# Routed expert MLP chain with residuals, built from split-precision matrix products

A Trainium2 kernel in raw Bass, and a series of changes to it. Each change is traced through the code, then its result is given.

The kernel handles four batches. The first is unrolled and the other three run in a `Fori(1, B)` loop on each engine, with 24 hidden chunks (`CH`) per batch. The sync queue loads weight pieces into three `raw` slots, the scalar engine copies nearly every chunk to a high part, and the vector engine subtracts to get the low part, after which the tensor engine adds three products per operand pair. Gate and up results alternate between two banks each (`bank_a`, `bank_b`). The activated product passes through the two tiles of `hid` into the down products, while routing, biases, LoRA operands and the later layers are fitted between chunks. Counting semaphores such as `split_lo`, `a_ready`, `hid_ready` and `down_done` order all of it, and their targets come from helpers such as `splits_done` and `hiddens_before`.

## The inputs

The reference program's inputs, by name, type and shape:

~~~text
x: float32 [4, 512, 256]
cond_8: float32 [4, 8]
L0_cond_skill_gate: float32 [8, 256, 1024]
L0_cond_skill_up: float32 [8, 256, 1024]
L0_cond_skill_down: float32 [8, 1024, 256]
L0_cond_shared_gate: float32 [256, 1024]
L0_cond_shared_up: float32 [256, 1024]
L0_cond_shared_down: float32 [1024, 256]
L1_cond_W_up: float32 [8, 512, 256]
L1_cond_b_up: float32 [8, 512]
L1_cond_W_gate: float32 [8, 512, 256]
L1_cond_b_gate: float32 [8, 512]
L1_cond_W_down: float32 [8, 256, 512]
L1_cond_b_down: float32 [8, 256]
L2_cond_weight: float32 [8, 256, 256]
L2_cond_mask: float32 [256, 256]
L2_cond_bias: float32 [256]
L3_cond_W_base: float32 [256, 256]
L3_cond_b_base: float32 [256]
L3_cond_As: float32 [8, 16, 256]
L3_cond_Bs: float32 [8, 256, 16]
~~~

## The kernel

This version passes the check below. Parts that the changes do not touch are left out, as marked.

~~~python
import numpy as np
import concourse.bass as bass
from concourse import mybir
from contextlib import ExitStack
F32 = mybir.dt.float32
F32R = mybir.dt.float32r
I32 = mybir.dt.int32
U32 = mybir.dt.uint32
ALU = mybir.AluOpType
ACT = mybir.ActivationFunctionType
AX = mybir.AxisListType
P = 128
B, S, D = 4, 512, 256
E = 8
I0 = 1024
H1 = 512
R = 16
KD = D // P
NQ = S // P
MLP_CHUNKS = I0 // P
CH = 3 * MLP_CHUNKS
C1 = H1 // P
PIECES = CH // 2
RAW_SLOTS = 3
W_SLOTS = 4
KIND = 2 * 3
SCALE = 1.0 / 12
LORA_SCALE = 32.0 / R
PICK = 5 + E
HALF = S // 2
PREP_AT = {2: ("route",), 3: ("x", 1), 4: ("x", 2), 5: ("x", 3), 6: ("turn",), 8: ("bias",), 9: ("rows",)}
PREPS = [("x", 0)] + [PREP_AT[i] for i in sorted(PREP_AT)]
# ... lines 33 to 36 left out
OUT_AT = 8
C_AT = 11
A_FROM = 9
A_SPLIT_AT = A_FROM + E + 2
CA_AT = CH - 1
XSUM_AT = 14
TURN_AT = 15
SPLIT_AHEAD = 2
WARM = (6, 2)
def first(b):
    return isinstance(b, int) and b == 0
def hiddens_before(b):
    return 0 if first(b) else b * (CH + C1) - C1
def splits_done(b, i):
    return b * (CH - 2) + i + 1
def highs_done(b, i):
    return splits_done(b, i) - 2
def tails_before(b):
    return b * 3 - 1 + len(PREPS) if not first(b) else len(PREPS)
def hidden_of(b, i):
    return i + (0 if first(b) or i <= L1_AFTER else C1)
def turned(i):
    c, odd = divmod(i - TURN_AT, 2)
    return c if 0 <= c < C1 and not odd else None
ROUTE_STEPS = 13
A_STEPS = E + 3
def product_of(b, what):
    return ("out", "c", "ca").index(what) + 1 - first(b)
def half_slot(m):
    return slice(None), (m % 4) // 2, slice((m % 2) * HALF, (m % 2 + 1) * HALF)
def last_of_slot(m):
    return m - 3 if m >= 4 else m // 2 - 1
def raw_slot(p):
    return (p - 1) % RAW_SLOTS if p else RAW_SLOTS - 1
def raw_uses(b, p):
    s = raw_slot(p)
    per = sum(raw_slot(q) == s for q in range(1, PIECES))
    return per * b + sum(raw_slot(q) == s for q in range(1, p + 1))
def build(nc, t):
    ctx = ExitStack()
    with ctx:
        def sb(name, shape, dt=F32):
            return ctx.enter_context(nc.sbuf_tensor(name, shape, dt))
        def sem(name):
            return ctx.enter_context(nc.semaphore(name))
# ... lines 82 to 133 left out
        ident = sb("ident", [P, P])
        ones = sb("ones", [B, P])
        expand = sb("expand", [E, P])
        logits = sb("logits", [B, E])
# ... lines 138 to 144 left out
        top_p = sb("top_p", [B, 8])
        arg_p = sb("arg_p", [B, 8], U32)
        pick = sb("pick", [B, PICK])
        wsum = sb("wsum", [B, 1])
        wrec = sb("wrec", [B, 1])
        wnorm = sb("wnorm", [B, 2])
        wpart = sb("wpart", [B, 2])
        warm = hid[:, 0, 0:P]
        pick_diag = sb("pick_diag", [B, B, PICK])
        picks = sb("picks", [P, B, PICK])
        chosen = sb("chosen", [1, B * 3], I32)
        cond_t = sb("cond_t", [E, B])
        y_lora = sb("y_lora", [P, B])
        bias1_raw = sb("bias1_raw", [P, 2 * C1 + KD])
        bias1 = sb("bias1", [P, 2 * C1 + KD])
        spare = sb("spare", [P, 3])
        mine = sb("mine", [P, PICK])
        bank_a = [ctx.enter_context(nc.psum_tensor(f"bank_a{n}", [P, S], F32)) for n in range(2)]
        bank_b = [ctx.enter_context(nc.psum_tensor(f"bank_b{n}", [P, S], F32)) for n in range(2)]
        out0 = ctx.enter_context(nc.psum_tensor("out0", [P, KD, S], F32))
        tail = ctx.enter_context(nc.psum_tensor("tail", [P, KD, S], F32))
        raw_in = [sem(f"raw_in{s}") for s in range(RAW_SLOTS)]
        first_in = [sem(f"first_in{c}") for c in range(2)]
        first_down_in = [sem(f"first_down_in{c}") for c in range(2)]
        x0_in = [sem(f"x0_in{k}") for k in range(KD)]
        x_in = [None] + [sem(f"x_in{b}") for b in range(1, B)]
        cond_in = sem("cond_in")
        w2_in = sem("w2_in")
        turn_in = sem("turn_in")
        l3_in = sem("l3_in")
        w1_in = sem("w1_in")
# ... lines 176 to 178 left out
        const_pool = sem("const_pool")
        const_dve = sem("const_dve")
        route_step = sem("route_step")
        exp_done = sem("exp_done")
        chosen_ready = sem("chosen_ready")
        prep_step = sem("prep_step")
        split_hi = sem("split_hi")
        split_lo = sem("split_lo")
        a_ready = sem("a_ready")
        b_ready = sem("b_ready")
# ... lines 189 to 191 left out
        hid_lo_ready = sem("hid_lo_ready")
        down_done = sem("down_done")
        turn_f = sem("turn_f")
        turn_hi = sem("turn_hi")
# ... lines 196 to 226 left out
        block = ctx.enter_context(nc.Block())
        def wait(eng, semaphore, value):
            if not (isinstance(value, int) and value <= 0):
                eng.wait_ge(semaphore, value)
        def batch_cols(b):
            return bass.ds(b * S, S)
        def split_slots(i):
            if i < 2:
                return res_hi[:, i], res_lo[:, i]
            s = (i - 2) % W_SLOTS
            return w_hi[:, s], w_lo[:, s]
        @block.sync
        def _(sp):
            def load_piece(p, after, gate, up, down):
                s, c = raw_slot(p), (2 * p) % MLP_CHUNKS
                if after is not None:
                    sp.wait_ge(split_lo, after)
                cols = slice(c * P, (c + 2) * P)
                for n, w in ((0, gate), (2, up)):
                    sp.dma_start(raw[:, s, n:n + 2, :],
                                 w.rearrange("(k p) i -> p k i", p=P)[:, :, cols]).then_inc(raw_in[s], 16)
                for c2 in range(2):
                    sp.dma_start(raw[:, s, 4:6, c2 * P:(c2 + 1) * P],
                                 down[(c + c2) * P:(c + c2 + 1) * P, :]
                                 .rearrange("p (j d) -> p j d", j=KD)).then_inc(raw_in[s], 16)
            shared = [t["L0_cond_shared_" + n] for n in ("gate", "up", "down")]
            skill = [t["L0_cond_skill_" + n] for n in ("gate", "up", "down")]
            def expert_pieces(b, n, between={}):
                e = sp.value_load(chosen[0:1, bass.ds(b * 3 + n, 1)], min_val=0, max_val=E - 1)
                rows = [w[bass.ds(e, 1)].rearrange("a r c -> (a r) c") for w in skill]
                for p in range(4 * (n + 1), 4 * (n + 2)):
                    if p % 4 in between:
                        between[p % 4]()
                    load_piece(p, splits_done(b, 2 * (p - RAW_SLOTS) + 1), *rows)
            def load_l1(e, raw1, name):
                w = t["L1_cond_" + name][bass.ds(e, 1)].rearrange("a (n j) (k q i) -> q j (a k) n i", j=32, q=4, i=32)
                for q in range(4):
                    sp.dma_start(raw1[32 * q:32 * (q + 1)].rearrange("j k (n i) -> j k n i", i=32), w[q])\
                        .then_inc(w1_in, 16)
            l1_weights = ((raw_gate1, "W_gate"), (raw_down1, "W_down"), (raw_up1, "W_up"))
            x_rows = t["x"].rearrange("b (p q) d -> b p q d", q=NQ)
            for k in range(KD):
                cols = slice(k * P, (k + 1) * P)
                sp.dma_start(x_nat[:, 0, :, cols], x_rows[0][:, :, cols]).then_inc(x0_in[k], 16)
            for c in range(2):
                cols = slice(c * P, (c + 1) * P)
                if c == 1:
                    for n, w in ((0, shared[0]), (2, shared[1])):
                        sp.dma_start(raw[:, raw_slot(0), n:n + 2, cols],
                                     w.rearrange("(k p) i -> p k i", p=P)[:, :, cols]).then_inc(first_in[c], 16)
                sp.dma_start(raw[:, raw_slot(0), 4:6, cols], shared[2][cols, :].rearrange("p (j d) -> p j d", j=KD))\
                  .then_inc(first_down_in[c], 16)
            load_piece(1, None, *shared)
            load_piece(2, None, *shared)
            for b in range(1, B):
                sp.dma_start(x_nat[:, b], x_rows[b]).then_inc(x_in[b], 16)
            load_piece(3, splits_done(0, 1), *shared)
            sp.wait_ge(chosen_ready, 1)
            expert_pieces(0, 0)
            free = ((tail_ready, PREPS.index(("turn",)) + 1),
                    (tail_free, PREPS.index(("bias",)) + 1),
                    (l3_lo, 1))
            def load_first_l1(n):
                sp.wait_ge(*free[n])
                load_l1(sp.value_load(chosen[0:1, 2:3], min_val=0, max_val=E - 1), *l1_weights[n])
            expert_pieces(0, 1, {0: lambda: load_first_l1(0), 1: lambda: load_first_l1(1), 2: lambda: load_first_l1(2)})
            with sp.Fori(1, B) as b:
                for p in range(1, 4):
                    last = max(q for q in range(1, PIECES) if raw_slot(q) == raw_slot(p))
                    load_piece(p, splits_done(b - 1, 2 * last + 1), *shared)
                sp.wait_ge(turn_f, 3 * C1 * b)
                e = sp.value_load(chosen[0:1, bass.ds(b * 3 + 2, 1)], min_val=0, max_val=E - 1)
                for raw1, name in l1_weights:
                    load_l1(e, raw1, name)
                expert_pieces(b, 0)
                expert_pieces(b, 1)
            for h in range(2):
                sp.wait_ge(out_ready, 2 * (B - 1) + 1 + 2 * h)
                sp.dma_start(t["out"][B - 1].rearrange("(p q) d -> p q d", q=NQ)[:, 2 * h:2 * h + 2],
                             out_sb[:, 2 * h:2 * h + 2, :]).then_inc(last_stored, 16)
            sp.wait_ge(last_stored, 32)
        @block.gpsimd
        def _(pool):
            pool.dma_start(logits[:, :], t["cond_8"]).then_inc(cond_in, 16)
            nc.gpsimd.memset(ident[:, :], 0.0).then_inc(const_pool, 1)
            nc.gpsimd.memset(expand[:, :], 1.0).then_inc(const_pool, 1)
            pool.wait_ge(const_pool, 2)
            nc.gpsimd.affine_select(out=ident[:, :], in_=ident[:, :], compare_op=ALU.not_equal, fill=1.0, base=0,
                                    pattern=[[-1, P]], channel_multiplier=1).then_inc(const_pool, 1)
            nc.gpsimd.affine_select(out=expand[:, :], in_=expand[:, :], compare_op=ALU.is_ge, fill=0.0, base=0,
                                    pattern=[[1, P]], channel_multiplier=-R).then_inc(const_pool, 1)
            pool.wait_ge(const_pool, 4)
            nc.gpsimd.affine_select(out=expand[:, :], in_=expand[:, :], compare_op=ALU.is_ge, fill=0.0, base=R - 1,
                                    pattern=[[-1, P]], channel_multiplier=R).then_inc(const_pool, 1)
            pool.wait_ge(split_lo, 2)
            pool.dma_start(base_nat, t["L3_cond_W_base"].rearrange("(k p) d -> p k d", p=P)).then_inc(turn_in, 16)
            for k in range(KD):
                pool.dma_start(b3_nat[:, k], t["L3_cond_Bs"][:, k * P:(k + 1) * P, :].rearrange("e o r -> o e r"))\
                    .then_inc(turn_in, 16)
            pool.dma_start(a3, t["L3_cond_As"].rearrange("e r c -> (e r) c")).then_inc(l3_in, 16)
            row = lambda name: t[name].rearrange("(a n) -> a n", a=1)
            pool.dma_start(bias3_b[:, :], row("L3_cond_b_base").broadcast_to([B, D])).then_inc(rows_moved, 16)
            pool.dma_start(bias2_rows, row("L2_cond_bias").broadcast_to([P, D])).then_inc(l3_in, 16)
            pool.dma_start(bias2[:, :], t["L2_cond_bias"].rearrange("(k p) -> p k", p=P),
                           allow_slow_non_contiguous=True).then_inc(l3_in, 16)
            pool.dma_start(mask_nat[:, :].rearrange("p (k d) -> p k d", k=KD),
                           t["L2_cond_mask"].rearrange("(k p) d -> p k d", p=P)).then_inc(w2_in, 16)
            pool.wait_ge(tail_ready, PREPS.index(("x", B - 1)) + 1)
            for k in range(KD):
                pool.dma_start(w2_raw[:, :, k * D:(k + 1) * D],
                               t["L2_cond_weight"][:, k * P:(k + 1) * P, :].rearrange("g p d -> p g d")).then_inc(w2_in, 16)
            def load_biases(b):
                e = pool.value_load(chosen[0:1, bass.ds(b * 3 + 2, 1)], min_val=0, max_val=E - 1)
                for n, name in enumerate(("b_up", "b_gate", "b_down")):
                    width = KD if n == 2 else C1
                    pool.dma_start(bias1_raw[:, n * C1:n * C1 + width], t["L1_cond_" + name][bass.ds(e, 1)]
                                   .rearrange("a (c p) -> p (a c)", p=P), allow_slow_non_contiguous=True)\
                        .then_inc(bias1_in, 16)
            def store(b):
                pool.wait_ge(out_ready, 2 * (b + 1))
                pool.dma_start(t["out"][bass.ds(b, 1)].rearrange("a (p q) d -> p (a q) d", q=NQ),
                               out_sb[:, :, :]).then_inc(rows_moved, 16)
            pool.wait_ge(chosen_ready, 1)
            load_biases(0)
            with pool.Fori(1, B) as b:
                store(b - 1)
                pool.wait_ge(bias1_staged, b)
                load_biases(b)
            pool.wait_ge(rows_moved, 16 * B)
        @block.scalar
        def _(act):
            def split(b, i):
                p = i // 2
                act.wait_ge(raw_in[raw_slot(p)], 64 * raw_uses(b, p))
                if i - W_SLOTS >= 2:
                    wait(act, down_done, hiddens_before(b) + hidden_of(b, i - W_SLOTS) + 1)
                elif not first(b):
                    last = max(c for c in range(CH) if c >= 2 and (c - i) % W_SLOTS == 0)
                    act.wait_ge(down_done, hiddens_before(b) - CH + last + 1)
                nc.scalar.activation(split_slots(i)[0], raw[:, raw_slot(p), :, (i % 2) * P:(i % 2 + 1) * P],
                                     ACT.Copy).then_inc(split_hi, 1)
            def activate(b, n, func, bias=None):
                act.wait_ge(a_ready, hiddens_before(b) + n + 1)
                wait(act, hid_lo_ready, hiddens_before(b) + n - 1)
                kw = {} if bias is None else {"bias": bias}
                nc.scalar.activation(hid[:, n % 2], bank_a[n % 2][:, :], func, **kw).then_inc(act_ready, 1)
            def hidden_hi(b, n):
                act.wait_ge(hid_ready, hiddens_before(b) + n + 1)
                wait(act, down_done, hiddens_before(b) + n - 1)
                nc.scalar.activation(hid_hi[:, n % 2], hid[:, n % 2], ACT.Copy).then_inc(hid_hi_ready, 1)
            def prep_hi(what):
                if what[0] == "x":
                    act.wait_ge(tail_ready, PREPS.index(what) + 1)
                    for k in range(KD):
                        nc.scalar.activation(x_hi[:, k, batch_cols(what[1])], tail[:, k, :], ACT.Copy)\
                            .then_inc(x_hi_ready, 1)
                if what[0] == "bias":
                    act.wait_ge(l3_in, 48)
                    nc.scalar.activation(a3_hi[:, :], a3, ACT.Copy).then_inc(l3_hi, 1)
                    act.wait_ge(l3_f, 1)
                    nc.scalar.activation(b3_y_hi[:, :], b3_y, ACT.Copy).then_inc(l3_hi, 1)
            def turn_chunk_hi(b, c):
                act.wait_ge(turn_f, 3 * (C1 * b + c + 1))
                nc.scalar.activation(w1_hi[:, c].rearrange("p n m -> p (n m)"), turned_w, ACT.Copy).then_inc(turn_hi, 1)
            def l1_chunks(b, n0):
                for c in range(C1):
                    if c == 0:
                        act.wait_ge(bias1_staged, b)
                    activate(b, n0 + c, ACT.Silu, bias1[:, c:c + 1])
                    hidden_hi(b, n0 + c)
            def weights_split_hi(hi, whole, ready):
                act.wait_ge(*ready)
                nc.scalar.activation(hi[:, :], whole, ACT.Copy).then_inc(weights_hi, 1)
            def residual_hi(b, stage):
                for k in range(KD):
                    act.wait_ge(xs_ready, 4 * (b - 1) + 2 * stage + k + 1)
                    nc.scalar.activation(xs_hi[:, k], xs[:, k], ACT.Copy).then_inc(xs_hi_ready, 1)
            def second_half_highs(stage):
                for k in range(KD):
                    act.wait_ge(end_f, KD * (2 * stage + 1) + k + 1)
                    nc.scalar.activation(xs_hi[:, k, HALF:S], xs[:, k, HALF:S], ACT.Copy).then_inc(end_half1, 1)
            def last_l1():
                act.wait_ge(bias1_staged, B)
                nc.scalar.activation(spare[:, 0:1], bias1[:, 0:1], ACT.Silu)
                for m in range(2 * C1):
                    slot = half_slot(m)
                    act.wait_ge(a_ready, hiddens_before(B) + m + 1)
                    act.wait_ge(hid_lo_ready, hiddens_before(B) + last_of_slot(m))
                    nc.scalar.activation(hid[slot], bank_a[m % 2][:, 0:HALF], ACT.Silu,
                                         bias=bias1[:, m % C1:m % C1 + 1]).then_inc(act_ready, 1)
                    if m == 1:
                        second_half_highs(0)
                    act.wait_ge(hid_ready, hiddens_before(B) + m + 1)
                    act.wait_ge(down_done, hiddens_before(B) + last_of_slot(m))
                    nc.scalar.activation(hid_hi[slot], hid[slot], ACT.Copy).then_inc(hid_hi_ready, 1)
            def batch(b, with_tail):
                for i in range(CH):
                    n = hidden_of(b, i)
                    activate(b, n, ACT.Gelu_apprx_tanh)
                    if first(b) and i == 0:
                        hidden_hi(b, n)
                    if i + SPLIT_AHEAD < CH:
                        split(b, i + SPLIT_AHEAD)
                    if not first(b) or i:
                        hidden_hi(b, n)
                    if first(b) and i in PREP_AT:
                        prep_hi(PREP_AT[i])
                    if with_tail:
                        if i == 0:
                            residual_hi(b, 0)
                        if i == L1_AFTER:
                            l1_chunks(b, n + 1)
                        if i == X2_AT:
                            residual_hi(b, 1)
                    if i == C_AT:
                        weights_split_hi(c3_hi, c3[:, :], (weights_f, b + 1))
                    if i == CA_AT:
                        weights_split_hi(ca_hi, tail[:, 1, :], (tail_ready, tails_before(b) + product_of(b, "ca")))
                    if i == A_SPLIT_AT:
                        weights_split_hi(a2_hi, a2[:, :], (a2_step, A_STEPS * (b + 1)))
                    if turned(i - 1) is not None:
                        turn_chunk_hi(b, turned(i - 1))
            for n, w in ((0, "gate"), (2, "up")):
                act.dma_start(raw[:, raw_slot(0), n:n + 2, 0:P],
                              t["L0_cond_shared_" + w].rearrange("(k p) i -> p k i", p=P)[:, :, 0:P]).then_inc(first_in[0], 16)
            act.wait_ge(const_dve, 1)
            nc.scalar.activation(spare[0:B, 1:2], ones[:, 0:1], ACT.Exp)
            for k, ready in ((0, x0_turned), (1, tail_ready)):
                act.wait_ge(ready, 1)
                nc.scalar.activation(x_hi[:, k, 0:S], tail[:, k, :], ACT.Copy).then_inc(x_hi_ready, 1)
            act.wait_ge(route_step, 3)
            nc.scalar.activation(expo[:, :], logits[:, :], ACT.Exp, bias=neg_max[:, :],
                                 accum_out=zsum[:, :]).then_inc(exp_done, 1)
            act.wait_ge(first_in[1], 32)
            nc.scalar.activation(res_hi[:, 1, 0:4], raw[:, raw_slot(0), 0:4, P:2 * P], ACT.Copy).then_inc(second_hi, 1)
            nc.scalar.activation(spare[0:B, 2:3], ones[:, 0:1], ACT.Gelu_apprx_tanh)
            batch(0, False)
            with act.Fori(1, B) as b:
                batch(b, True)
            last_l1()
            second_half_highs(1)
        @block.vector
        def _(dve):
            def split(b, i):
                dve.wait_ge(split_hi, highs_done(b, i))
                hi, lo = split_slots(i)
                nc.vector.tensor_tensor(lo, raw[:, raw_slot(i // 2), :, (i % 2) * P:(i % 2 + 1) * P],
                                        hi.bitcast(F32), ALU.subtract).then_inc(split_lo, 1)
            def hidden(b, n, weight=None, bias=None):
                dve.wait_ge(act_ready, hiddens_before(b) + n + 1)
                dve.wait_ge(b_ready, hiddens_before(b) + n + 1)
                tile, bank = hid[:, n % 2], bank_b[n % 2][:, :]
                if bias is not None:
                    ins = nc.vector.scalar_tensor_tensor(tile, bank, bias, tile, ALU.add, ALU.mult)
                elif weight is not None:
                    ins = nc.vector.scalar_tensor_tensor(tile, bank, weight, tile, ALU.mult, ALU.mult)
                else:
                    ins = nc.vector.tensor_tensor(tile, bank, tile, ALU.mult)
                ins.then_inc(hid_ready, 1)
            def hidden_lo(b, n):
                dve.wait_ge(hid_hi_ready, hiddens_before(b) + n + 1)
                nc.vector.tensor_tensor(hid_lo[:, n % 2], hid[:, n % 2], hid_hi[:, n % 2].bitcast(F32),
                                        ALU.subtract).then_inc(hid_lo_ready, 1)
# ... lines 490 to 497 left out
            def turn_chunk_lo(b, c):
                dve.wait_ge(turn_f, 3 * (C1 * b + c + 1))
                dve.wait_ge(turn_hi, C1 * b + c + 1)
                hi, lo = (w[:, c].rearrange("p n m -> p (n m)") for w in (w1_hi, w1_lo))
                nc.vector.tensor_tensor(lo, turned_w, hi.bitcast(F32), ALU.subtract).then_inc(turn_lo, 1)
# ... lines 503 to 508 left out
            def stage_bias1(b):
                dve.wait_ge(bias1_in, 48 * b)
                nc.vector.tensor_copy(bias1[:, :], bias1_raw[:, :]).then_inc(bias1_staged, 1)
            def stage_mine(b):
                nc.vector.tensor_copy(mine[:, :], picks[:, bass.ds(b, 1)].rearrange("p a c -> p (a c)"))\
                    .then_inc(mine_staged, 1)
            def a2_steps(b, i):
                n = i - A_FROM
                wait(dve, a2_step, b * A_STEPS + n)
                if n == 0:
                    dve.wait_ge(w2_in, 48)
# ... lines 520 to 533 left out
            def c3_sum(b):
                dve.wait_ge(tail_ready, tails_before(b) + product_of(b, "c"))
                nc.vector.tensor_tensor(c3[:, :], tail[:, 0, :], base_t[:, :, :].rearrange("p k d -> p (k d)"), ALU.add)\
                    .then_inc(weights_f, 1)
            def weights_split_lo(b, n, hi, lo, whole):
                dve.wait_ge(weights_hi, 3 * b + n)
                nc.vector.tensor_tensor(lo[:, :], whole, hi[:, :].bitcast(F32), ALU.subtract).then_inc(weights_lo, 1)
            def residual_lo(b, stage):
                for k in range(KD):
                    dve.wait_ge(xs_hi_ready, 4 * (b - 1) + 2 * stage + k + 1)
                    nc.vector.tensor_tensor(xs_lo[:, k], xs[:, k], xs_hi[:, k].bitcast(F32), ALU.subtract)\
                        .then_inc(xs_lo_ready, 1)
            def x_sum(b):
                for k in range(KD):
                    cols = batch_cols(b)
                    nc.vector.tensor_tensor(xs[:, k], x_lo[:, k, cols].bitcast(F32), x_hi[:, k, cols].bitcast(F32),
                                            ALU.add).then_inc(xsum_ready, 1)
            def x1(b):
                dve.wait_ge(down_done, hiddens_before(b))
                dve.wait_ge(xsum_ready, 2 * b)
                for k in range(KD):
                    nc.vector.tensor_tensor(xs[:, k], out0[:, k, :], xs[:, k], ALU.add).then_inc(xs_ready, 1)
                residual_lo(b, 0)
            def x2(b, n_last):
                dve.wait_ge(down_done, hiddens_before(b) + n_last + 1)
                for k in range(KD):
                    nc.vector.scalar_tensor_tensor(xs[:, k], tail[:, k, :], bias1[:, 2 * C1 + k:2 * C1 + k + 1],
                                                   xs[:, k], ALU.add, ALU.add).then_inc(xs_ready, 1)
                residual_lo(b, 1)
            def output_rows(b, q, tiles, sums):
                row = bias_all[:, bass.ds(b - 1, 1)].broadcast_to([P, tiles, D])
                nc.vector.tensor_tensor(out_sb[:, q:q + tiles], sums.rearrange("p (q d) -> p q d", q=tiles), row,
                                        ALU.add).then_inc(out_ready, 1)
            def output(b):
                dve.wait_ge(tail_ready, tails_before(b) + product_of(b, "out"))
                dve.wait_ge(rows_moved, 16 * b)
                for h in range(2):
                    output_rows(b, 2 * h, 2, tail[:, h, :])
            def half(tensor, k, h):
                return tensor[:, k, h * HALF:(h + 1) * HALF]
# ... lines 574 to 578 left out
            def end_highs(stage, products, done):
                for k in range(KD):
                    dve.wait_ge(*done[k])
                    end_sum(stage, 0, k, products, half(xs_hi, k, 0)).then_inc(end_hi, 1)
# ... lines 583 to 621 left out
            def chain(ins):
                steps[0] += 1
                ins.then_inc(prep_step, 1)
                dve.wait_ge(prep_step, steps[0])
# ... lines 626 to 667 left out
            def l3_operand():
                for b in range(B):
                    ins = nc.vector.tensor_scalar(b3_y[:, b * D:(b + 1) * D], b3_t[:, :], y_lora[:, b:b + 1], None, ALU.mult)
                ins.then_inc(l3_f, 1)
            def l3_operand_lo():
                dve.wait_ge(l3_hi, 2)
                nc.vector.tensor_tensor(b3_y_lo[:, :], b3_y, b3_y_hi[:, :].bitcast(F32), ALU.subtract).then_inc(l3_lo, 1)
            route_steps = [0]
            def step(ins):
                route_steps[0] += 1
                ins.then_inc(route_step, 1)
                dve.wait_ge(route_step, route_steps[0])
# ... lines 680 to 704 left out
            def batch(b, with_tail):
                for i in range(CH):
                    n = hidden_of(b, i)
                    if i == MLP_CHUNKS:
                        dve.wait_ge(mine_staged, b + 1)
                    m = i // MLP_CHUNKS
                    hidden(b, n, weight=mine[:, m - 1:m] if m else None)
                    if first(b) and i == 0:
                        first_down_parts(1)
                        hidden_lo(b, n)
                    if i + SPLIT_AHEAD < CH:
                        split(b, i + SPLIT_AHEAD)
                    if not first(b) or i:
                        hidden_lo(b, n)
                    if first(b) and i == 0:
                        route_top2()
                        route_shares()
                    if first(b) and i in PREP_AT:
                        prep(PREP_AT[i])
                    if first(b) and i == L3_OPERAND_AT:
                        l3_operand()
                    if first(b) and i == L3_LO_AT:
                        l3_operand_lo()
                    if with_tail:
                        if i == 0:
                            x1(b)
                            weights_split_lo(b - 1, 3, ca_hi, ca_lo, tail[:, 1, :])
                            stage_mine(b)
                            stage_bias1(b)
                        if i == L1_AFTER:
                            l1_chunks(b, n + 1)
                        if i == X2_AT:
                            x2(b, hidden_of(b, L1_AFTER) + C1)
                        if i == OUT_AT:
                            output(b)
                    if i == C_AT:
                        c3_sum(b)
                        weights_split_lo(b, 1, c3_hi, c3_lo, c3[:, :])
                    if A_FROM <= i <= A_FROM + E + 1:
                        a2_steps(b, i)
                    if i == A_SPLIT_AT:
                        weights_split_lo(b, 2, a2_hi, a2_lo, a2[:, :])
                    if turned(i) is not None:
                        turn_chunk(b, turned(i))
                    if turned(i - 1) is not None:
                        turn_chunk_lo(b, turned(i - 1))
                    if i == XSUM_AT:
                        x_sum(b)
            nc.vector.memset(warm, 0.0).then_inc(warm_ready, 1)
            nc.vector.memset(ones[:, :], 1.0).then_inc(const_dve, 1)
            route_maximum()
            def first_down_parts(c):
                part = raw[:, raw_slot(0), 4:6, c * P:(c + 1) * P]
                dve.wait_ge(first_down_in[c], 16)
                nc.vector.tensor_copy(res_hi[:, c, 4:6], part).then_inc(first_down_hi, 1)
                dve.wait_ge(first_down_hi, c + 1)
                nc.vector.tensor_tensor(res_lo[:, c, 4:6], part, res_hi[:, c, 4:6].bitcast(F32), ALU.subtract)\
                    .then_inc(split_lo, 1)
            gate_up = [raw[:, raw_slot(0), 0:4, c * P:(c + 1) * P] for c in range(2)]
            dve.wait_ge(first_in[0], 32)
            nc.vector.tensor_copy(res_hi[:, 0, 0:4], gate_up[0]).then_inc(first_hi, 1)
            dve.wait_ge(first_hi, 1)
# ... lines 767 to 773 left out
            nc.vector.tensor_tensor(res_lo[:, 1, 0:4], gate_up[1], res_hi[:, 1, 0:4].bitcast(F32), ALU.subtract)\
                .then_inc(second_lo, 1)
            first_down_parts(0)
            batch(0, False)
# ... lines 778 to 788 left out
        def _(pe):
            def product(out, w_hi_, w_lo_, v_hi, v_lo, start, stop):
                nc.tensor.matmul(out, w_hi_, v_hi, start=start, stop=False)
                nc.tensor.matmul(out, w_hi_, v_lo, start=False, stop=False)
                return nc.tensor.matmul(out, w_lo_, v_hi, start=False, stop=stop)
            def gate_up(b, pair, weights, v_hi, v_lo):
                hi, lo = weights
                wait_pair_free(b, pair)
                for bank, n, done in ((bank_a, 0, a_ready), (bank_b, 2, b_ready)):
                    for k in range(KD):
                        ins = product(bank[pair % 2][:, :], hi[:, n + k], lo[:, n + k], v_hi(k), v_lo(k), k == 0, k == KD - 1)
                    ins.then_inc(done, 1)
            def down(b, n, weights, banks, start, stop):
                hi, lo = weights
                pe.wait_ge(hid_hi_ready, hiddens_before(b) + n + 1)
                for j in range(KD):
                    nc.tensor.matmul(banks[:, j, :], hi[:, 4 + j], hid_hi[:, n % 2], start=start, stop=False)
                    nc.tensor.matmul(banks[:, j, :], lo[:, 4 + j], hid_hi[:, n % 2], start=False, stop=False)
                pe.wait_ge(hid_lo_ready, hiddens_before(b) + n + 1)
                for j in range(KD):
                    ins = nc.tensor.matmul(banks[:, j, :], hi[:, 4 + j], hid_lo[:, n % 2], start=False, stop=stop)
                ins.then_inc(down_done, 1)
            def wait_pair_free(b, pair):
                if pair >= 2 or not first(b):
                    pe.wait_ge(hid_ready, hiddens_before(b) + pair - 1)
            def first_gate_up():
                (hi, lo), cols = split_slots(0), slice(0, S)
                banks = ((bank_a[0][:, :], 0), (bank_b[0][:, :], 2))
                pe.wait_ge(first_hi, 1)
                for k in range(KD):
                    pe.wait_ge(x_hi_ready, k + 1)
                    for bank, n in banks:
                        nc.tensor.matmul(bank, hi[:, n + k], x_hi[:, k, cols], start=k == 0, stop=False)
                pe.wait_ge(first_lo, 1)
                for bank, n in banks:
                    for k in range(KD):
                        nc.tensor.matmul(bank, lo[:, n + k], x_hi[:, k, cols], start=False, stop=False)
                pe.wait_ge(tail_free, 1)
                for (bank, n), done in zip(banks, (a_ready, b_ready)):
                    for k in range(KD):
                        ins = nc.tensor.matmul(bank, hi[:, n + k], x_lo[:, k, cols], start=False, stop=k == KD - 1)
                    ins.then_inc(done, 1)
            def l0_gate_up(b, i):
                if first(b) and i == 0:
                    return first_gate_up()
                if i >= 2:
                    pe.wait_ge(split_lo, splits_done(b, i))
                elif first(b):
                    pe.wait_ge(second_lo, 1)
                gate_up(b, hidden_of(b, i), split_slots(i),
                        lambda k: x_hi[:, k, batch_cols(b)], lambda k: x_lo[:, k, batch_cols(b)])
            def l0_down(b, i):
                if i == 0 and first(b):
                    pe.wait_ge(split_lo, 1)
                if i == 0 and not first(b):
                    pe.wait_ge(xs_ready, 4 * (b - 1) + 2)
                down(b, hidden_of(b, i), split_slots(i), out0, i == 0, i == CH - 1)
            def last_down(b):
                down(b, -1, split_slots(CH - 1), out0, False, True)
            def last_down_banks():
                hi, lo = split_slots(CH - 1)
                tile = (hiddens_before(B) - 1) % 2
                pe.wait_ge(hid_lo_ready, hiddens_before(B))
                for j, done in ((0, bank0_done), (1, down_done)):
                    product(out0[:, j, :], hi[:, 4 + j], lo[:, 4 + j], hid_hi[:, tile], hid_lo[:, tile], False, True)\
                        .then_inc(done, 1)
            def l1_gate_up(b, c, pair):
                if c == 0:
                    pe.wait_ge(turn_lo, C1 * b)
                    pe.wait_ge(xs_lo_ready, 4 * (b - 1) + 2)
                gate_up(b, pair, (w1_hi[:, c], w1_lo[:, c]), lambda k: xs_hi[:, k], lambda k: xs_lo[:, k])
            def l1_down(b, c, n):
                if c == 0:
                    pe.wait_ge(weights_lo, 3 * b)
                down(b, n, (w1_hi[:, c], w1_lo[:, c]), tail, c == 0, c == C1 - 1)
            def c_product(b):
                if first(b):
                    pe.wait_ge(tail_free, len(PREPS))
                    pe.wait_ge(l3_lo, 1)
                else:
                    pe.wait_ge(out_ready, 2 * b)
                for k in range(KD):
                    rows, cols = slice(k * P, (k + 1) * P), bass.ds(b * D, D)
                    ins = product(tail[:, 0, k * D:(k + 1) * D], a3_hi[:, rows], a3_lo[:, rows],
                                  b3_y_hi[:, cols], b3_y_lo[:, cols], True, True)
                ins.then_inc(tail_ready, 1)
            def ca_product(b):
                pe.wait_ge(weights_lo, 3 * b + 2)
                for j in range(KD):
                    for k in range(KD):
                        rows = slice(k * D + j * P, k * D + (j + 1) * P)
                        cols = slice(k * D, (k + 1) * D)
                        ins = product(tail[:, 1, j * D:(j + 1) * D], a2_hi[:, rows], a2_lo[:, rows],
                                      c3_hi[:, cols], c3_lo[:, cols], k == 0, k == KD - 1)
# ... lines 883 to 891 left out
            def x4(b):
                pe.wait_ge(xs_lo_ready, 4 * (b - 1) + 4)
                x4_tiles(range(NQ), lambda q: tail[:, q // 2, (q % 2) * D:(q % 2 + 1) * D]).then_inc(tail_ready, 1)
            def last_tail():
                def first_halves():
# ... lines 897 to 906 left out
                    for m, n in items:
                        for k in range(KD):
                            ins = nc.tensor.matmul(place(m, n), w1_hi[:, m, n + k], xs_lo[:, k, 0:HALF],
                                                   start=False, stop=k == KD - 1)
                        ins.then_inc(b_ready if n else a_ready, 1)
                def gate_up_half(m):
                    h, c = m // C1, m % C1
# ... lines 914 to 921 left out
                def down_half(m):
# ... lines 923 to 925 left out
                    for j in range(KD):
                        ins = product((tail, out0)[h][:, j, cols], w1_hi[:, c, 4 + j], w1_lo[:, c, 4 + j],
                                      hid_hi[slot], hid_lo[slot], c == 0, c == C1 - 1)
                        if m == 2 * C1 - 1 and j == 0:
                            ins.then_inc(bank0_done, 1)
                    ins.then_inc(down_done, 1)
                def last_x4():
                    tiles = ((bank_a[1][:, 0:D], 2), (bank_b[1][:, 0:D], 3))
# ... lines 934 to 961 left out
            def prep(what):
                use = PREPS.index(what)
                wait(pe, tail_free, use)
                one = lambda out, lhs, rhs: nc.tensor.matmul(out, lhs, rhs, start=True, stop=True)
                if what[0] == "x":
# ... lines 967 to 1000 left out
            def batch(b, with_tail):
                for i in range(CH):
                    l0_gate_up(b, i)
                    if first(b) and i in PREP_AT:
                        prep(PREP_AT[i])
                    if i == 0:
                        if with_tail:
                            last_down(b)
                    elif with_tail and i == X2_AT:
                        l1_down(b, C1 - 1, hidden_of(b, L1_AFTER) + C1)
                    else:
                        l0_down(b, i - 1)
                    if with_tail:
                        if i == L1_AFTER:
                            n0 = hidden_of(b, i)
                            for c in range(C1):
                                l1_gate_up(b, c, n0 + 1 + c)
                                if c == 0:
                                    l0_down(b, i)
                                else:
                                    l1_down(b, c - 1, n0 + c)
                        if i == OUT_AT:
                            x4(b)
                    if i == C_AT:
                        c_product(b)
                    if i == CA_AT:
                        ca_product(b)
            def warm_up(times):
                for _ in range(times):
                    nc.tensor.matmul(out0[:, 0, 0:P], warm, warm, start=True, stop=True)
            pe.wait_ge(warm_ready, 1)
            warm_up(WARM[0])
            pe.wait_ge(const_pool, 5)
            pe.wait_ge(const_dve, 1)
            prep(("x", 0))
            warm_up(WARM[1])
# ... lines 1037 to 1041 left out
INPUTS = ["x", "cond_8", "L0_cond_skill_gate", "L0_cond_skill_up", "L0_cond_skill_down", "L0_cond_shared_gate",
# ... lines 1043 to 1045 left out
def kernel(**inputs):
# ... lines 1047 to 1052 left out
    for name in INPUTS:
        a = np.ascontiguousarray(inputs[name])
        arrays[f"in_{name}"] = a
        tensors[name] = nc.dram_tensor(f"in_{name}", a.shape, mybir.dt.from_np(a.dtype), kind="ExternalInput").ap()
    tensors["out"] = nc.dram_tensor("out_x4", (B, S, D), mybir.dt.float32, kind="ExternalOutput").ap()
# ... lines 1058 to 1061 left out
~~~

## The check

Each version is built for the chip and then run in the instruction-level simulator with its race detector on. The run must end, and the outputs must be finite and agree with the reference within bounds. A version can fail by a data race (a PSUM bank conflict among them), a semaphore race, a deadlock, NaN or inf, wrong values, a read of memory that it has not written, or a refusal by the build. The simulator fills memory that was never written with NaN and refuses most reads of bytes that still belong to an earlier tile.

## Change 1, to the kernel above

~~~diff
--- before.py
+++ after.py
@@ -157,7 +157,7 @@
         y_lora = sb("y_lora", [P, B])
         bias1_raw = sb("bias1_raw", [P, 2 * C1 + KD])
         bias1 = sb("bias1", [P, 2 * C1 + KD])
-        spare = sb("spare", [P, 3])
+        spare = sb("spare", [P, 1])
         mine = sb("mine", [P, PICK])
         bank_a = [ctx.enter_context(nc.psum_tensor(f"bank_a{n}", [P, S], F32)) for n in range(2)]
         bank_b = [ctx.enter_context(nc.psum_tensor(f"bank_b{n}", [P, S], F32)) for n in range(2)]
@@ -318,7 +318,6 @@
             pool.wait_ge(const_pool, 4)
             nc.gpsimd.affine_select(out=expand[:, :], in_=expand[:, :], compare_op=ALU.is_ge, fill=0.0, base=R - 1,
                                     pattern=[[-1, P]], channel_multiplier=R).then_inc(const_pool, 1)
-            pool.wait_ge(split_lo, 2)
             pool.dma_start(base_nat, t["L3_cond_W_base"].rearrange("(k p) d -> p k d", p=P)).then_inc(turn_in, 16)
             for k in range(KD):
                 pool.dma_start(b3_nat[:, k], t["L3_cond_Bs"][:, k * P:(k + 1) * P, :].rearrange("e o r -> o e r"))\
@@ -407,7 +406,7 @@
                     nc.scalar.activation(xs_hi[:, k, HALF:S], xs[:, k, HALF:S], ACT.Copy).then_inc(end_half1, 1)
             def last_l1():
                 act.wait_ge(bias1_staged, B)
-                nc.scalar.activation(spare[:, 0:1], bias1[:, 0:1], ACT.Silu)
+                nc.scalar.activation(spare[:, :], bias1[:, 0:1], ACT.Silu)
                 for m in range(2 * C1):
                     slot = half_slot(m)
                     act.wait_ge(a_ready, hiddens_before(B) + m + 1)
@@ -449,8 +448,8 @@
             for n, w in ((0, "gate"), (2, "up")):
                 act.dma_start(raw[:, raw_slot(0), n:n + 2, 0:P],
                               t["L0_cond_shared_" + w].rearrange("(k p) i -> p k i", p=P)[:, :, 0:P]).then_inc(first_in[0], 16)
-            act.wait_ge(const_dve, 1)
-            nc.scalar.activation(spare[0:B, 1:2], ones[:, 0:1], ACT.Exp)
+            act.wait_ge(warm_ready, 1)
+            nc.scalar.activation(spare[:, :], warm[:, 0:1], ACT.Exp)
             for k, ready in ((0, x0_turned), (1, tail_ready)):
                 act.wait_ge(ready, 1)
                 nc.scalar.activation(x_hi[:, k, 0:S], tail[:, k, :], ACT.Copy).then_inc(x_hi_ready, 1)
@@ -459,7 +458,7 @@
                                  accum_out=zsum[:, :]).then_inc(exp_done, 1)
             act.wait_ge(first_in[1], 32)
             nc.scalar.activation(res_hi[:, 1, 0:4], raw[:, raw_slot(0), 0:4, P:2 * P], ACT.Copy).then_inc(second_hi, 1)
-            nc.scalar.activation(spare[0:B, 2:3], ones[:, 0:1], ACT.Gelu_apprx_tanh)
+            nc.scalar.activation(spare[:, :], warm[:, 0:1], ACT.Gelu_apprx_tanh)
             batch(0, False)
             with act.Fori(1, B) as b:
                 batch(b, True)
~~~

The change narrows `spare` to one column shared by three dummy activations, two of which now read `warm` (the first after `warm_ready`), and drops the pool's `split_lo` wait before the `base_nat` load. Two things are to be checked: whether every `warm` read is ordered against all writers of `hid[:, 0]`, and whether the bytes under `base_nat`, `b3_nat` and `a3` are free when their loads start.

`warm` is `hid[:, 0, 0:P]`, set by `nc.vector.memset(warm, 0.0).then_inc(warm_ready, 1)`. The Exp waits `warm_ready` at 1. The two `x_hi` copies follow it, and `first_gate_up` waits `x_hi_ready` at 2 before raising `a_ready`, so the first `activate` writes `hid[:, 0]` after the Exp's read. The Gelu stands behind those copies without an increment, so its read is not ordered before that write. For the pool, `split_lo` at 2 counts the two `first_down_parts` calls, which touch neither `warm` nor `spare`.

`spare` now has one column, and Exp and Gelu both write `spare[:, :]`. The Exp has no `then_inc`. The next increment behind it, `x_hi_ready`, returns to the scalar engine through `a_ready`, which `activate` waits on only after the Gelu. Two writes to the same bytes therefore have no semaphore between them: a data race at the Gelu, met before the `hid` fault one activation later. The bytes are scratch, so a chip's output would not suffer; the race detector's rule is broken.

Verdict: it fails with a data race.

Result: the version failed with a data race.

~~~text
RaceCondition: Single-core race (core 0)
WRITE(spare) without proper synchronization with prior op WRITE(spare) which is Activation instruction #3, but this WRITE is only synchronized with Activation instructions through #0.
Prior Instruction I-666 : ACT Activation wait:S[warm_ready]>=1 out=[dt.float32@spare_set:[[1, 128], [1, 1]]] in=[dt.float32@hid_set:[[1024, 128], [1, 1]], 0, 1, 0] func=ActivationFunctionType.Exp 
Current Instruction I-675 : ACT Activation out=[dt.float32@spare_set:[[1, 128], [1, 1]]] in=[dt.float32@hid_set:[[1024, 128], [1, 1]], 0, 1, 0] func=ActivationFunctionType.Gelu_apprx_tanh 
~~~

## Change 2, to the kernel above

~~~diff
--- before.py
+++ after.py
@@ -318,7 +318,6 @@
             pool.wait_ge(const_pool, 4)
             nc.gpsimd.affine_select(out=expand[:, :], in_=expand[:, :], compare_op=ALU.is_ge, fill=0.0, base=R - 1,
                                     pattern=[[-1, P]], channel_multiplier=R).then_inc(const_pool, 1)
-            pool.wait_ge(split_lo, 2)
             pool.dma_start(base_nat, t["L3_cond_W_base"].rearrange("(k p) d -> p k d", p=P)).then_inc(turn_in, 16)
             for k in range(KD):
                 pool.dma_start(b3_nat[:, k], t["L3_cond_Bs"][:, k * P:(k + 1) * P, :].rearrange("e o r -> o e r"))\
@@ -459,7 +458,7 @@
                                  accum_out=zsum[:, :]).then_inc(exp_done, 1)
             act.wait_ge(first_in[1], 32)
             nc.scalar.activation(res_hi[:, 1, 0:4], raw[:, raw_slot(0), 0:4, P:2 * P], ACT.Copy).then_inc(second_hi, 1)
-            nc.scalar.activation(spare[0:B, 2:3], ones[:, 0:1], ACT.Gelu_apprx_tanh)
+            nc.scalar.activation(spare[:, 2:3], warm[:, 0:1], ACT.Gelu_apprx_tanh)
             batch(0, False)
             with act.Fori(1, B) as b:
                 batch(b, True)
~~~

The change makes the dummy Gelu activation read `warm[:, 0:1]` into `spare[:, 2:3]` on all partitions, and drops the pool's `split_lo` wait before the `base_nat` load. Two things are to be checked: whether the scalar engine's earlier waits order that read after the memset of `warm`, and whether the bytes under `base_nat`, `b3_nat` and `a3` are free when their loads start.

The vector engine issues `nc.vector.memset(warm, 0.0)` and then the memset of `ones` that raises `const_dve`. The scalar engine waits `const_dve` at 1 before its first activation, and the vector queue is strict FIFO, so the Gelu reads `warm` after the memset. For the pool, `split_lo` at 2 counts the two `first_down_parts` calls, which read `raw` slot 2. `load_piece(3, splits_done(0, 1), *shared)` refills that slot on the same count, so the pool's loads do not lie there.

`warm` is also `hid[:, 0, 0:P]`, and the next activation, `activate(0, 0)`, writes `hid[:, 0]`. It waits `a_ready` at 1, while its `hid_lo_ready` target is -1 and is skipped. `first_gate_up` raises `a_ready` after `x_hi_ready` at 2, and both `x_hi` copies stand before the Gelu. The Gelu has no `then_inc`, so no semaphore carries its completion before that write. The write of `hid` is unordered against the Gelu's read, a data race. The value only reaches scratch `spare[:, 2:3]`, so a chip's output would not change; the detector's rule is broken.

Verdict: it fails with a data race.

Result: the version failed with a data race.

~~~text
RaceCondition: Single-core race (core 0)
WRITE(hid) without proper synchronization with prior op READ(hid) which is Activation instruction #8, but this WRITE is only synchronized with Activation instructions through #5.
Prior Instruction I-675 : ACT Activation out=[dt.float32@spare_set+2:[[3, 128], [1, 1]]] in=[dt.float32@hid_set:[[1024, 128], [1, 1]], 0, 1, 0] func=ActivationFunctionType.Gelu_apprx_tanh 
Current Instruction I-677 : ACT Activation wait:S[a_ready]>=1 out=[dt.float32@hid_set:[[1024, 128], [1, 512]]] in=[dt.float32@bank_a0_set:[[512, 128], [1, 512]], 0, 1, 0] func=ActivationFunctionType.Gelu_apprx_tanh  update:S[act_ready]++1
~~~

## Change 3, to the kernel above

~~~diff
--- before.py
+++ after.py
@@ -270,10 +270,9 @@
                 sp.dma_start(x_nat[:, 0, :, cols], x_rows[0][:, :, cols]).then_inc(x0_in[k], 16)
             for c in range(2):
                 cols = slice(c * P, (c + 1) * P)
-                if c == 1:
-                    for n, w in ((0, shared[0]), (2, shared[1])):
-                        sp.dma_start(raw[:, raw_slot(0), n:n + 2, cols],
-                                     w.rearrange("(k p) i -> p k i", p=P)[:, :, cols]).then_inc(first_in[c], 16)
+                for n, w in ((0, shared[0]), (2, shared[1])):
+                    sp.dma_start(raw[:, raw_slot(0), n:n + 2, cols],
+                                 w.rearrange("(k p) i -> p k i", p=P)[:, :, cols]).then_inc(first_in[c], 16)
                 sp.dma_start(raw[:, raw_slot(0), 4:6, cols], shared[2][cols, :].rearrange("p (j d) -> p j d", j=KD))\
                   .then_inc(first_down_in[c], 16)
             load_piece(1, None, *shared)
@@ -318,7 +317,6 @@
             pool.wait_ge(const_pool, 4)
             nc.gpsimd.affine_select(out=expand[:, :], in_=expand[:, :], compare_op=ALU.is_ge, fill=0.0, base=R - 1,
                                     pattern=[[-1, P]], channel_multiplier=R).then_inc(const_pool, 1)
-            pool.wait_ge(split_lo, 2)
             pool.dma_start(base_nat, t["L3_cond_W_base"].rearrange("(k p) d -> p k d", p=P)).then_inc(turn_in, 16)
             for k in range(KD):
                 pool.dma_start(b3_nat[:, k], t["L3_cond_Bs"][:, k * P:(k + 1) * P, :].rearrange("e o r -> o e r"))\
~~~

The change makes the sync engine also load the first chunk's shared gate and up columns, which the scalar queue loads too, and drops the pool's `split_lo` wait before the `base_nat` load. Two things are to be checked: whether `first_in[0]` at 32 means no write to those `raw` columns is in flight, and whether the bytes under `base_nat` and `b3_nat` are free when their loads start.

The scalar queue already issues two loads into `raw[:, raw_slot(0), n:n + 2, 0:P]`, for `n` = 0 and 2, each adding 16 to `first_in[0]`. With the `if c == 1:` gone, the sync queue issues the same two at `c` = 0, and no `sp.wait_ge` stands before them. The Trainium skill's page "DMA: Bandwidth & Descriptors" gives the waited completion semaphore as the only order between such transfers. So two writes of the same gate columns in slot 2 are in flight together, unordered: a data race between the two loads.

`first_in[0]` now collects 64, while `dve.wait_ge(first_in[0], 32)` still asks for 32. The two gate loads alone give 16 + 16, so the vector copy can read up columns that have not landed, which would harm a chip. That second fault comes later, since the overlap of the writes exists before the count reaches 32. The pool's dropped wait on `split_lo` at 2 counts the `first_down_parts` calls and has no part in these loads.

Verdict: it fails with a data race.

Result: the version failed with a data race.

~~~text
RaceCondition: Single-core race (core 0)
WRITE(raw) without proper synchronization with prior op WRITE(raw) that updates first_in0 to 16, but this WRITE only waited on first_in0 >= 0. Both are SDMA packets (numbered per (queue, engine) ring, over the whole run, in the order their producers registered them): prior is packets on HWDGE queue of Activation (qActDynamicHW) engines 0,1,2,3,4,5,6,7,8,9,10,11,12,13,14,15 (#0 on engine 0); current is packets on HWDGE queue of SP (qSPDynamicHW) engines 0,1,2,3,4,5,6,7,8,9,10,11,12,13,14,15 (#2 on engine 0): different DMA queues, and nothing but a waited semaphore orders packets across queues.  [cut]
[cut]
~~~
